# A change to a kernel

A Trainium2 kernel in raw Bass. Each change is traced through the code before it is run; then its result is given, and at the end why.

## The inputs

From the reference program:

~~~python
kernel_name = 'mk_seq_postln_d1_jaxref_r4_1a6f00'
~~~

The reference program's inputs, by name, type and shape:

~~~text
L0_attn_hidden_states: float32 [8, 512, 256]
L0_attn_Wq: float32 [256, 256]
L0_attn_Wk: float32 [256, 256]
L0_attn_fc1_w: float32 [16, 1]
L0_attn_fc1_b: float32 [16]
L0_attn_fc2_w: float32 [256, 16]
L0_attn_fc2_b: float32 [256]
L0_ffn_P_w: float32 [64, 256]
L0_ffn_U1: float32 [12, 64]
L0_ffn_U2: float32 [12, 64]
L0_ffn_U3: float32 [12, 64]
L0_ffn_W1: float32 [12, 256, 256]
L0_ffn_W2: float32 [12, 256, 256]
L0_ffn_b2: float32 [12, 256]
~~~

## The kernel

This version passes the check below. Parts that the changes do not touch are left out, as marked.

~~~python
from contextlib import ExitStack
import numpy as np
import concourse.bass as bass
from concourse import mybir
ALU = mybir.AluOpType
ACT = mybir.ActivationFunctionType
AX = mybir.AxisListType
ENGINE = mybir.EngineType
F32 = mybir.dt.float32
F16 = mybir.dt.float16
BF16 = mybir.dt.bfloat16
I32 = mybir.dt.int32
U32 = mybir.dt.uint32
P = 128
DIM = 256
NC = DIM // P
NSEQ, SEQ = 8, 512
TPS = SEQ // P
NT = NSEQ * TPS
INNER = 16
PAD = 32
NE = 12
NS = NE + 1
TOPK = 3
NR = 3
NM = 2
REC = 4
NREC = NE // TOPK
GROUPS = TPS * NM
EPS = 1e-5
# ... lines 31 to 34 left out
C_MASK = C_IDENT + P
C_TRI = C_MASK + P
C_PICK = C_TRI + GROUPS * NE
C_EVEC = C_PICK + GROUPS * NREC * REC
C_ONES = C_EVEC + 1
NCONST = C_ONES + 1
def shape_constants():
# ... lines 42 to 45 left out
    assert half == P
    c[:, C_COS:C_COS + SEQ] = np.cos(ang).T
    c[:, C_SIN:C_SIN + SEQ] = np.sin(ang).T
    c[:, C_IDENT:C_IDENT + P] = np.eye(P)
    q, k = np.arange(P)[:, None], np.arange(P)[None, :]
    c[:, C_MASK:C_MASK + P] = np.where(k > q, MASKED, 0.0)
    n = GROUPS * NE
    i, j = np.arange(n)[:, None], np.arange(n)[None, :]
# ... lines 54 to 63 stand in the diff
    return c
def build(nc, x, xT, wqkT, gate, fc2, p_w, uT, w1T, w2T, b2e, constb, constf, out):
    ctx = ExitStack()
    with ctx:
        def sb(name, shape, dt):
            return ctx.enter_context(nc.sbuf_tensor(name, shape, dt))
        def ps(name, shape, dt=F32):
            return ctx.enter_context(nc.psum_tensor(name, shape, dt))
        def sem(name):
            return ctx.enter_context(nc.semaphore(name))
        xs = sb("xs", [P, NT, DIM], F32)
        x1 = sb("x1", [P, TPS, DIM], F32)
        x1T = sb("x1T", [P, NT, 2, NC, P], F16)
        W = sb("W", [P, NM, NS, 2, NC * DIM], F16)
        xTb = sb("xTb", [P, 2, NC, SEQ], F32)
        wqk = sb("wqk", [P, NC, 4, P], F32)
# ... lines 80 to 86 stand in the diff
        uTs = sb("uTs", [64, NR * NE], F32)
        MT = sb("MT", [P, 2, NC, NR * NE], F16)
        MTf = sb("MTf", [P, NC, NR * NE], F32)
        qk = sb("qk", [P, 2, NC, SEQ], BF16)
        xcos = sb("xcos", [P, 2, NC, SEQ], BF16)
        xsin = sb("xsin", [P, 2, NC, SEQ], BF16)
        qkr = sb("qkr", [P, 2, NC, SEQ], BF16)
        expd = sb("expd", [P, 2, SEQ], BF16)
        o = sb("o", [P, 2, TPS], F32)
        hg = sb("hg", [P, TPS, PAD], F32)
        hgT = sb("hgT", [P, P], F32)
        stats = sb("stats", [P, TPS, 6], F32)
        mv = sb("mv", [P, TPS, 2], F32)
# ... lines 100 to 115 stand in the diff
        used = sb("used", [GROUPS * NE, 1], F32)
        usedb = sb("usedb", [GROUPS * NE, 1], BF16)
        rank = sb("rank", [GROUPS * NE, 1], F32)
        onehot = sb("onehot", [GROUPS * NE, GROUPS * NREC * REC], BF16)
        ids = sb("ids", [1, NT, NREC, NM, REC], I32)
        wtmp = sb("wtmp", [P, 2, NC * DIM], F32)
# ... lines 122 to 125 left out
        scale = sb("scale", [P, 3], F32)
        iscale = sb("iscale", [P, 3], F32)
        cscale = sb("cscale", [P, NR], F32)
        acc1 = sb("acc1", [P, 2, DIM], F32)
        hact = sb("hact", [P, 2, DIM], F32)
        hT = sb("hT", [P, 2, 2, NC, P], F16)
        st2 = sb("st2", [P, 2, 6], F32)
        mv2 = sb("mv2", [P, 2, 2], F32)
# ... lines 134 to 140 stand in the diff
        ld_w = sem("ld_w")
        proj_done = sem("proj_done")
        qk_copied = sem("qk_copied")
        rope_done = sem("rope_done")
        score_done = sem("score_done")
        exp_done = sem("exp_done")
# ... lines 147 to 157 stand in the diff
        z_done = sem("z_done")
        z_copied = sem("z_copied")
        ez_in = sem("ez_in")
        ez_done = sem("ez_done")
        mask_done = sem("mask_done")
        count_done = sem("count_done")
        used_done = sem("used_done")
        rank_done = sem("rank_done")
# ... lines 166 to 176 stand in the diff
        amaxa_done = sem("amaxa_done")
        scale_done = sem("scale_done")
# ... lines 179 to 184 stand in the diff
        pool_step = sem("pool_step")
        m1_done = sem("m1_done")
        m1_init = sem("m1_init")
        m1_free = sem("m1_free")
# ... lines 189 to 202 left out
        def const(col, n, rows=P):
            return cb[0:rows, col:col + n]
        def wait(eng, s, value):
            if not (isinstance(value, int) and value <= 0):
                eng.wait_ge(s, value)
        def hold(eng, s, value):
            eng.wait_ge(s, value)
# ... lines 210 to 220 stand in the diff
                step(t, t < NT, 1 <= t <= NT, t >= 2)
        def load_ids(engine, t):
            _, v = nc.values_load_multi_w_load_instructions(
                ids[0:1, t, 0, :, :].rearrange("p m r -> p (m r)"), engines=[engine], min_val=0, max_val=NE,
                skip_runtime_bounds_check_because="an id is a sum of one-hot entries times 1..12")
            return v[0:REC], v[REC:2 * REC]
        def further_groups(eng, engine, first, t, m, group):
# ... lines 228 to 242 left out
        def _(sp):
            def load_seq(b):
                wait(sp, proj_done, 4 * (b - 1) if not isinstance(b, int) or b > 1 else 0)
                parity = b % 2
                sp.dma_start(xTb[:, bass.ds(parity, 1), :, :].rearrange("p a c n -> p (a c) n"),
                             xT[bass.ds(b, 1), :, :, :].rearrange("a p c n -> p (a c) n")).then_inc(ld_seq, 16)
                sp.dma_start(xs[:, bass.ds(b * TPS, TPS), :],
                             x[bass.ds(b, 1), :, :, :].rearrange("a t p d -> p (a t) d")).then_inc(ld_seq, 16)
            load_seq(0)
            sp.dma_start(pws[:, :, :], p_w.rearrange("k (c p) -> k c p", c=NC)).then_inc(ld_const, 16)
            sp.dma_start(uTs[:, :], uT).then_inc(ld_const, 16)
            sp.dma_start(fc2s[:, :], fc2).then_inc(ld_const, 16)
            sp.dma_start(b2s[:, :], b2e).then_inc(ld_const, 16)
            sp.wait_ge(ld_seq, 32)
            load_seq(1)
            for m, w in ((0, w1T), (1, w2T)):
                sp.dma_start(Wf[:, m * NS + 1:(m + 1) * NS, :], w.rearrange("p e n -> p e n")).then_inc(ld_w, 16)
                sp.wait_ge(ld_w, 16 * (m + 1))
            with sp.Fori(2, NSEQ) as b:
                sp.wait_ge(ld_seq, 32 * b)
                load_seq(b)
            with sp.Fori(0, NT) as t:
                sp.wait_ge(y_done, t + 1)
                sp.dma_start(out[bass.ds(t, 1), :, :].rearrange("a p d -> p (a d)"),
                             xs[:, bass.ds(t, 1), :].rearrange("p a d -> p (a d)")).then_inc(stored, 16)
            sp.wait_ge(stored, 16 * NT)
        @block.gpsimd
        def _(pool):
            steps = [0]
            def link(ins):
                steps[0] += 1
                ins.then_inc(pool_step, 1)
                pool.wait_ge(pool_step, steps[0])
            pool.memset(minus_half[:, :], -0.5).then_inc(zero_done, 1)
            pool.memset(C[:, :, :, 0:1], 0.0).then_inc(zero_done, 1)
            pool.memset(C3[:, :, :], 0.0).then_inc(zero_done, 1)
# ... lines 279 to 295 stand in the diff
                    link(pool.tensor_copy(W[:, m, e, 0, :], tmp))
                    pool.tensor_tensor(W[:, m, e, 1, :], tmp, W[:, m, e, 0, :], ALU.subtract).then_inc(w_split, 1)
            base = steps[0]
            with pool.Fori(0, NT, 2) as t:
                for p in range(2):
                    hold(pool, mv2_done, t + p + 1)
                    pool.tensor_scalar(ve2[:, p:p + 1], mv2[:, p, 1:2], EPS, 0.0, ALU.add, ALU.add)\
                        .then_inc(pool_step, 1)
                    pool.wait_ge(pool_step, t + (base + p + 1))
                    pool.tensor_tensor(rstd2[:, p:p + 1], ve2[:, p:p + 1], minus_half[:, 0:1], ALU.pow)\
                        .then_inc(rstd2_done, 1)
        @block.scalar
        def _(act):
            act.dma_start(wqk[:, :, :, :], wqkT).then_inc(ld_const, 16)
# ... lines 310 to 348 stand in the diff
                p = t % 2
                if second:
                    act.wait_ge(hT_done, t)
                    act.activation(hT[:, 1 - p, 0, :, :].rearrange("p c n -> p (c n)"), bank[HT][:, 0:DIM], ACT.Copy,
                                   scale=ipow2[:, 0:1]).then_inc(hhi_done, 1)
                if first:
                    v, _ = load_ids(ENGINE.Activation, t)
                    act.wait_ge(m1_done, TOPK * t + 1)
                    b = MIX1[(TOPK * p) % 2]
                    act.activation(acc1[:, p, :], bank[b][:, 0:DIM], ACT.Copy,
                                   scale=C[:, t, 0, bass.ds(v[0], 1)])\
                        .then_inc(m1_init, 1)
                    act.wait_ge(m1_free, 2 * t + 4)
                    act.activation(hact[:, p, :], acc1[:, p, :], ACT.Gelu).then_inc(gelu_done, 1)
            act.wait_ge(ids_done, NSEQ)
            act.wait_ge(C_done, NSEQ)
            by_tile(ffn)
        @block.tensor
# ... lines 367 to 421 stand in the diff
                            pe.matmul(sc[:, 0:n], qkr[:, 0, c, t * P:(t + 1) * P], qkr[:, 1, c, 0:n],
# ... lines 423 to 457 stand in the diff
            mm.then_inc(M_done, 1)
            by_sequence(step)(pe)
            extras = pe.alloc_register("pe_extras")
            pe.reg_mov(extras, 0)
            def slot(where, lhs, m, e, s):
                k = 0
                for c in range(NC):
                    for hx, hw in ((0, 0), (0, 1), (1, 0)):
                        mm = pe.matmul(where[:, 0:DIM], lhs(hx, c),
# ... lines 467 to 469 left out
                mm.then_inc(s, 1)
# ... lines 471 to 480 left out
            def ffn(t, first, second, third):
# ... lines 482 to 493 left out
                if second:
                    pe.wait_ge(gelu_done, t)
                    pe.wait_ge(hlo_done, t)
                    for c in range(NC):
                        tr = pe.transpose(bank[HT][:, c * P:(c + 1) * P], hact[:, 1 - p, c * P:(c + 1) * P], identf[:, :])
                    tr.then_inc(hT_done, 1)
                if first:
                    v = loaded[t][0]
                    for j in range(TOPK):
                        if j < 2:
                            pe.wait_ge(m1_free, 2 * t + (j + 1))
                        else:
                            further(v, lambda hx, c: x1T[:, t, hx, c, :], 0, t)
# ... lines 507 to 513 stand in the diff
            def chain(s, per):
                count = [0, 0]
                def start(base):
                    count[0], count[1] = base, 0
                def link(ins, alone=False):
                    count[1] += 1
                    ins.then_inc(s, 1)
                    (hold if alone else wait)(*((dve, s, count[0] + count[1])))
                def end():
                    assert count[1] == per, count[1]
                return start, link, end
# ... lines 525 to 531 stand in the diff
                if not isinstance(b, int):
                    dve.wait_ge(score_done, TPS * b)
                cos = const(C_COS, SEQ).unsqueeze(1).to_broadcast([P, 4, SEQ])
                sin = const(C_SIN, SEQ).unsqueeze(1).to_broadcast([P, 4, SEQ])
                flat = [a[:, :, :, :].rearrange("p a c n -> p (a c) n") for a in (qk, xcos, xsin)]
                attn(dve.tensor_tensor(flat[1], flat[0], cos, ALU.mult))
                attn(dve.tensor_tensor(flat[2], flat[0], sin, ALU.mult))
# ... lines 539 to 580 stand in the diff
                        mx = dve.max(top8[:, g, :], zs[:, g, :])
                    route(mx, alone=True)
                    for g in range(n):
                        mi = dve.max_index(idx8[:, g, :], top8[:, g, :], zs[:, g, :])
                    route(mi)
                    dve.tensor_tensor(ez[:, :, :], zs[:, :, :], top8[:, :, 0:1].to_broadcast([P, n, NE]), ALU.subtract)\
                        .then_inc(ez_in, 1)
                    lanes = iota12[:, :].unsqueeze(1).to_broadcast([P, n, NE])
                    for j in range(TOPK):
# ... lines 590 to 636 stand in the diff
            for m in range(NM):
                dve.wait_ge(ld_w, 16 * (m + 1))
                dve.tensor_reduce(amax[:, m:m + 1], Wf[:, m * NS + 1:(m + 1) * NS, :], AX.XY, ALU.max,
# ... lines 640 to 642 left out
            setup(dve.tensor_scalar(pow2[:, :].bitcast(U32), amaxa[:, :].bitcast(U32), 0x7F800000, None,
                                    ALU.bitwise_and))
            setup(dve.reciprocal(ipow2[:, :], pow2[:, :]))
            setup(dve.tensor_scalar(scale[:, :], ipow2[:, :], 256.0, None, ALU.mult))
            setup(dve.tensor_scalar(iscale[:, :], pow2[:, :], 1.0 / 256.0, None, ALU.mult))
            setup(dve.memset(cscale[:, :], 1.0))
            setup(dve.tensor_copy(cscale[:, 0:1], iscale[:, 0:1]))
            setup(dve.tensor_tensor(cscale[:, 1:2], iscale[:, 1:2], pow2[:, 0:1], ALU.mult))
            dve.sem_inc(scale_done, 1)
            setup(dve.tensor_scalar(MTf[:, :, :], MTf[:, :, :], scale[:, 2:3], None, ALU.mult))
# ... lines 653 to 661 stand in the diff
                dve.scalar_tensor_tensor(sums, where[:, 0:DIM], C[:, t, m, bass.ds(e, 1)], sums, ALU.mult, ALU.add)\
                    .then_inc(s, 1)
            def further(first, sums, t, m):
# ... lines 665 to 674 left out
            def ffn(t, first, second, third):
# ... lines 676 to 678 left out
                if third:
                    u = t - 2
                    v = loaded.pop(u)[1]
                    sums = xs[:, u, :]
# ... lines 683 to 690 left out
                    dve.bn_stats(st2[:, p, :], sums).then_inc(dve_ffn, 1)
                    dve.wait_ge(dve_ffn, u + 1)
                    dve.bn_aggr(mv2[:, p, :], st2[:, p, :]).then_inc(mv2_done, 1)
                if second:
                    dve.wait_ge(hhi_done, t)
                    dve.scalar_tensor_tensor(hT[:, 1 - p, 1, :, :].rearrange("p c n -> p (c n)"), bank[HT][:, 0:DIM],
                                             ipow2[:, 0:1], hT[:, 1 - p, 0, :, :].rearrange("p c n -> p (c n)"),
                                             ALU.mult, ALU.subtract).then_inc(hlo_done, 1)
                if first:
                    v = loaded[t][0]
                    sums = acc1[:, p, :]
                    dve.wait_ge(m1_init, t + 1)
                    for j in (1, 2):
                        if j == 2:
                            dve.wait_ge(m1_free, 2 * t + 3)
                            further(v, sums, t, 0)
                        dve.wait_ge(m1_done, TOPK * t + (j + 1))
                        add_slot(sums, bank[MIX1[(TOPK * p + j) % 2]], t, 0, v[j], m1_free)
                if third:
                    dve.wait_ge(rstd2_done, u + 1)
                    dve.wait_ge(mv2_done, u + 1)
# ... lines 712 to 718 stand in the diff
    import ml_dtypes
    import concourse.bacc as _bacc
    from concourse import mybir as _mybir
# ... lines 722 to 731 stand in the diff
    b2e = np.zeros((P // PAD, PAD, DIM), np.float32)
    b2e[:, 1:NS] = a["L0_ffn_b2"]
    wqk = np.concatenate([a["L0_attn_Wq"], a["L0_attn_Wk"]]).T.reshape(NC, P, 4, P).transpose(1, 0, 2, 3)
    def experts(w):
        return w.transpose(2, 0, 1).reshape(NC, P, NE, DIM).transpose(1, 2, 0, 3).reshape(P, NE, NC * DIM)
    consts = np.zeros((P, P + NE), np.float32)
    consts[:, :P] = np.eye(P)
    consts[:, P:] = np.arange(NE)
    arrays = {
# ... lines 741 to 747 stand in the diff
        "w1T": experts(a["L0_ffn_W1"]),
        "w2T": experts(a["L0_ffn_W2"]),
        "b2e": b2e.reshape(P, DIM),
# ... lines 751 to 753 left out
    arrays = {"in_" + k: np.ascontiguousarray(v) for k, v in arrays.items()}
# ... lines 755 to 760 left out
~~~

## The check

Each version is built for the chip and then run in the instruction-level simulator with its race detector on. The run must end, and the outputs must be finite and agree with the reference within bounds. A version can fail by a data race, a semaphore race, a deadlock, NaN or inf, wrong values, a read of memory that it has not written, or a refusal by the build. The simulator fills memory that was never written with NaN and refuses most reads of bytes that still belong to an earlier tile.

## Change 1, to the kernel above

~~~diff
--- before.py
+++ after.py
@@ -54,10 +54,10 @@
     c[:n, C_TRI:C_TRI + n] = (i // NE == j // NE) & (i <= j)
     place = np.arange(NREC)[:, None] * TOPK + np.arange(REC)[None, :] + 1
     place[place > NE] = -1
-    pick = np.full((TPS, NM, NE, TPS, NREC, NM, REC), -1.0, np.float32)
+    pick = np.full((NM, TPS, NE, TPS, NREC, NM, REC), -1.0, np.float32)
     for t in range(TPS):
         for m in range(NM):
-            pick[t, m, :, t, :, m, :] = place
+            pick[m, t, :, t, :, m, :] = place
     c[:n, C_PICK:C_PICK + GROUPS * NREC * REC] = pick.reshape(n, -1)
     c[:n, C_EVEC] = np.arange(n) % NE + 1
     c[:, C_ONES] = 1
@@ -80,7 +80,7 @@
         cb = sb("cb", [P, NCONST], BF16)
         identf = sb("identf", [P, P], F32)
         iota12 = sb("iota12", [P, NE], F32)
-        gatew = sb("gatew", [P, 2, PAD], F32)
+        gatew = sb("gatew", [P, 2], F32)
         fc2s = sb("fc2s", [P, DIM], F32)
         b2s = sb("b2s", [P, DIM], F32)
         pws = sb("pws", [64, NC, P], F32)
@@ -100,16 +100,15 @@
         ve = sb("ve", [P, TPS], F32)
         rstd = sb("rstd", [P, TPS], F32)
         minus_half = sb("minus_half", [P, TPS], F32)
-        zs = sb("zs", [P, TPS * NR, NE], F32)
-        top8 = sb("top8", [P, TPS * NR, 8], F32)
-        idx8 = sb("idx8", [P, TPS * NR, 8], U32)
-        ez = sb("ez", [P, TPS * NR, NE], F32)
-        ez2 = sb("ez2", [P, TPS * NR, NE], F32)
-        picked = sb("picked", [P, 3, TPS * NR, NE], F32)
-        maskf = sb("maskf", [P, TPS * NR, NE], F32)
-        maskb = sb("maskb", [P, TPS, NM, NE], BF16)
-        esum = sb("esum", [P, TPS, NR], F32)
-        escale = sb("escale", [P, TPS, NR], F32)
+        zs = sb("zs", [P, NR * TPS, NE], F32)
+        top8 = sb("top8", [P, NR * TPS, 8], F32)
+        idx8 = sb("idx8", [P, NR * TPS, 8], U32)
+        ez = sb("ez", [P, NR * TPS, NE], F32)
+        ez2 = sb("ez2", [P, NR * TPS, NE], F32)
+        picked = sb("picked", [P, 3, NR * TPS, NE], BF16)
+        mask = sb("mask", [P, NR * TPS, NE], BF16)
+        esum = sb("esum", [P, NR, TPS], F32)
+        escale = sb("escale", [P, NR, TPS], F32)
         C = sb("C", [P, NT, NM, NS], F32)
         C3 = sb("C3", [P, TPS, PAD], F32)
         C3T = sb("C3T", [P, P], F32)
@@ -134,7 +133,8 @@
         ve2 = sb("ve2", [P, 2], F32)
         rstd2 = sb("rstd2", [P, 2], F32)
         bank = [ps(f"bank{i}", [P, 512]) for i in range(8)]
-        PROJ, SCORE, ROW, XPOSE, MISC = (0, 1), (2, 3), (4, 5), 6, 7
+        PROJ, SCORE, ROW, XPOSE, MISC = (0, 1), (2, 3), (4, 5), (6, 0), 7
+        Z = P
         MIX1, MIX2, EXTRA, HT = (0, 1), (2, 3), (4, 5), 6
         ld_const = sem("ld_const")
         ld_seq = sem("ld_seq")
@@ -147,11 +147,14 @@
         hg_done = sem("hg_done")
         hgT_done = sem("hgT_done")
         hgT_copied = sem("hgT_copied")
-        row_done = sem("row_done")
-        row_free = sem("row_free")
+        fc_done = sem("fc_done")
+        fc_added = sem("fc_added")
+        bias_done = sem("bias_done")
+        bias_added = sem("bias_added")
         mv_done = sem("mv_done")
         rstd_done = sem("rstd_done")
         x1_done = sem("x1_done")
+        xs_copied = sem("xs_copied")
         x1T_done = sem("x1T_done")
         x1hi_done = sem("x1hi_done")
         x1lo_done = sem("x1lo_done")
@@ -166,11 +169,14 @@
         onehot_done = sem("onehot_done")
         id_done = sem("id_done")
         ids_done = sem("ids_done")
+        esum_done = sem("esum_done")
+        rank_masked = sem("rank_masked")
+        recip_done = sem("recip_done")
+        escale_done = sem("escale_done")
         C3_done = sem("C3_done")
         C3T_done = sem("C3T_done")
         C3T_copied = sem("C3T_copied")
         C_done = sem("C_done")
-        xres_done = sem("xres_done")
         M_done = sem("M_done")
         MT_done = sem("MT_done")
         amax_done = sem("amax_done")
@@ -179,6 +185,7 @@
         w_split = sem("w_split")
         zero_done = sem("zero_done")
         dve_attn = sem("dve_attn")
+        dve_norm = sem("dve_norm")
         dve_route = sem("dve_route")
         dve_setup = sem("dve_setup")
         dve_ffn = sem("dve_ffn")
@@ -210,11 +217,13 @@
             if not isinstance(value, int):
                 eng.sem_inc(held, 1)
         def by_sequence(step):
+            step(0, True, False, False)
+            step(1, True, True, False)
             def run(eng):
-                step(0, True, False)
-                with eng.Fori(1, NSEQ) as b:
-                    step(b, True, True)
-                step(NSEQ, False, True)
+                with eng.Fori(2, NSEQ) as i:
+                    step(i, True, True, True)
+                step(NSEQ, False, True, True)
+                step(NSEQ + 1, False, False, True)
             return run
         def by_tile(step):
             for t in range(NT + 2):
@@ -279,17 +288,21 @@
             for m in range(NM):
                 pool.memset(Wf[:, m * NS, :], 0.0).then_inc(zero_done, 1)
             pool.wait_ge(zero_done, 5)
+            def norm(s):
+                pool.wait_ge(mv_done, s + 1)
+                if s:
+                    pool.wait_ge(x1_done, 2 * s)
+                link(pool.tensor_scalar(ve[:, :], mv[:, :, 1], EPS, 0.0, ALU.add, ALU.add))
+                pool.tensor_tensor(rstd[:, :], ve[:, :], minus_half[:, :], ALU.pow).then_inc(rstd_done, 1)
+            norm(0)
             pool.wait_ge(amax_done, 3)
             pool.partition_all_reduce(amaxa[:, :], amax[:, :], P, bass.bass_isa.ReduceOp.max).then_inc(amaxa_done, 1)
             pool.wait_ge(scale_done, 1)
             pieces = [(m, e) for m in range(NM) for e in range(1, NS)]
             per = len(pieces) // NSEQ
             for s in range(NSEQ):
-                pool.wait_ge(mv_done, TPS * (s + 1))
                 if s:
-                    pool.wait_ge(x1_done, TPS * s)
-                link(pool.tensor_scalar(ve[:, :], mv[:, :, 1], EPS, 0.0, ALU.add, ALU.add))
-                pool.tensor_tensor(rstd[:, :], ve[:, :], minus_half[:, :], ALU.pow).then_inc(rstd_done, 1)
+                    norm(s)
                 for i, (m, e) in enumerate(pieces[s * per:(s + 1) * per]):
                     tmp = wtmp[:, i % 2, :]
                     link(pool.tensor_scalar(tmp, Wf[:, m * NS + e, :], scale[:, m:m + 1], 0.0, ALU.mult, ALU.add))
@@ -310,39 +323,41 @@
             act.dma_start(cb[:, :], constb).then_inc(ld_const, 16)
             act.dma_start(identf[:, :], constf[:, 0:P]).then_inc(ld_const, 16)
             act.dma_start(iota12[:, :], constf[:, P:P + NE]).then_inc(ld_const, 16)
-            act.dma_start(gatew[:, :, :], gate).then_inc(ld_const, 16)
-            def step(b, attend, route):
-                s = b - 1
-                if route:
-                    act.wait_ge(hgT_done, s + 1)
-                    act.activation(hgT[:, :], bank[MISC][:, 0:P], ACT.Copy).then_inc(hgT_copied, 1)
+            act.dma_start(gatew[:, :], gate).then_inc(ld_const, 16)
+            def step(i, attend, norm, route):
+                if norm:
+                    act.wait_ge(hgT_done, i)
+                    act.activation(hgT[:, :], bank[XPOSE[0]][:, 0:P], ACT.Relu, bias=gatew[:, 1:2],
+                                   scale=gatew[:, 0:1]).then_inc(hgT_copied, 1)
                 if attend:
-                    if not isinstance(b, int):
-                        act.wait_ge(rope_done, b)
+                    if norm:
+                        act.wait_ge(rope_done, i)
                     for g in range(4):
-                        act.wait_ge(proj_done, 4 * b + (g + 1))
+                        act.wait_ge(proj_done, 4 * i + (g + 1))
                         act.activation(qk[:, g // 2, g % 2, :], bank[PROJ[g % 2]][:, :], ACT.Copy)\
                             .then_inc(qk_copied, 1)
                 if route:
+                    act.wait_ge(ez_in, i - 1)
+                    act.activation(ez2[:, :, :], ez[:, :, :], ACT.Exp).then_inc(ez_done, 1)
+                if attend:
+                    parity = i % 2
+                    if norm:
+                        act.wait_ge(hg_done, i)
                     for t in range(TPS):
-                        act.wait_ge(x1T_done, TPS * s + (t + 1))
-                        act.activation(x1T[:, bass.ds(TPS * s + t, 1), 0, :, :].rearrange("p a c n -> p (a c n)"),
-                                       bank[XPOSE][:, 0:DIM], ACT.Copy).then_inc(x1hi_done, 1)
-                if attend:
-                    if isinstance(b, int):
-                        parity = b % 2
-                    else:
-                        parity = b % 2
-                        act.wait_ge(hg_done, b)
-                    for t in range(TPS):
-                        act.wait_ge(score_done, TPS * b + (t + 1))
+                        act.wait_ge(score_done, TPS * i + (t + 1))
                         n = (t + 1) * P
                         act.activation(expd[:, t % 2, 0:n], bank[SCORE[t % 2]][:, 0:n], ACT.Exp, scale=float(DIM) ** -0.5,
                                        accum_out=o[:, bass.ds(parity, 1), t]).then_inc(exp_done, 1)
+                if norm:
+                    for h in range(2):
+                        act.wait_ge(x1T_done, 2 * (i - 1) + (h + 1))
+                        act.activation(x1T[:, bass.ds(TPS * (i - 1) + 2 * h, 2), 0, :, :].rearrange("p t c n -> p t (c n)"),
+                                       bank[XPOSE[h]][:, :].rearrange("p (t n) -> p t n", t=2), ACT.Copy)\
+                            .then_inc(x1hi_done, 1)
+                    act.wait_ge(x1_done, 2 * i)
+                    act.activation(xs[:, bass.ds(TPS * (i - 1), TPS), :], x1[:, :, :], ACT.Copy).then_inc(xs_copied, 1)
                 if route:
-                    act.wait_ge(ez_in, s + 1)
-                    act.activation(ez2[:, :, :], ez[:, :, :], ACT.Exp).then_inc(ez_done, 1)
-                    act.wait_ge(C3T_done, s + 1)
+                    act.wait_ge(C3T_done, i - 1)
                     act.activation(C3T[:, :], bank[MISC][:, 0:P], ACT.Copy).then_inc(C3T_copied, 1)
             by_sequence(step)(act)
             def ffn(t, first, second, third):
@@ -367,55 +382,73 @@
         def _(pe):
             pe.wait_ge(ld_const, 16 * 9)
             pe.wait_ge(ld_seq, 32)
-            def step(b, attend, route):
-                s = b - 1
+            def step(i, attend, norm, route):
+                a, s = i - 1, i - 2
                 def project(g):
                     if g == 0:
-                        pe.wait_ge(ld_seq, 32 * b + 32)
-                    if not (isinstance(b, int) and g < 2):
-                        pe.wait_ge(qk_copied, 4 * b + (g - 1))
+                        pe.wait_ge(ld_seq, 32 * i + 32)
+                        if route:
+                            pe.wait_ge(x1lo_done, 2 * (s + 1))
+                    if norm or g >= 2:
+                        pe.wait_ge(qk_copied, 4 * i + (g - 1))
                     for c in range(NC):
                         mm = pe.matmul(bank[PROJ[g % 2]][:, :], wqk[:, c, g, :],
-                                       xTb[:, bass.ds(b % 2, 1), c, :].rearrange("p a n -> p (a n)"),
+                                       xTb[:, bass.ds(i % 2, 1), c, :].rearrange("p a n -> p (a n)"),
                                        start=(c == 0), stop=(c == NC - 1))
                     mm.then_inc(proj_done, 1)
-                def rows(n, lhsT, rhs, t):
-                    pe.wait_ge(row_free, n + 1)
-                    lo, hi = PAD * t, PAD * (t + 1)
-                    pe.matmul(bank[ROW[t % 2]][:, 0:DIM], lhsT[lo:hi, :], rhs[lo:hi, :],
-                              start=True, stop=True).then_inc(row_done, 1)
+                def rows(n, lhsT, rhs, done):
+                    for t in range(TPS):
+                        lo, hi = PAD * t, PAD * (t + 1)
+                        if t >= 2:
+                            pe.wait_ge(done, TPS * n + (t - 1))
+                        pe.matmul(bank[ROW[t % 2]][:, t // 2 * DIM:(t // 2 + 1) * DIM], lhsT[lo:hi, :], rhs[lo:hi, :],
+                                  start=True, stop=True).then_inc(done, 1)
+                if norm:
+                    pe.wait_ge(hg_done, a + 1)
+                    if route:
+                        pe.wait_ge(x1lo_done, 2 * a)
+                    pe.transpose(bank[XPOSE[0]][:, 0:P], hg[:, :, :].rearrange("p t n -> p (t n)"), identf[:, :])\
+                        .then_inc(hgT_done, 1)
                 if route:
-                    pe.wait_ge(hg_done, s + 1)
-                    pe.wait_ge(C3T_copied, s + 1)
-                    pe.transpose(bank[MISC][:, 0:P], hg[:, :, :].rearrange("p t n -> p (t n)"), identf[:, :])\
-                        .then_inc(hgT_done, 1)
+                    pe.wait_ge(MT_done, 1)
+                    pe.wait_ge(x1lo_done, 2 * (s + 1))
+                    for t in range(TPS):
+                        zr = bank[MISC][:, Z + t * NR * NE:Z + (t + 1) * NR * NE]
+                        k = 0
+                        for c in range(NC):
+                            for hx, hm in ((0, 0), (0, 1), (1, 0)):
+                                mm = pe.matmul(zr, x1T[:, bass.ds(TPS * s + t, 1), hx, c, :].rearrange("p a n -> p (a n)"),
+                                               MT[:, hm, c, :], start=(k == 0), stop=(k == 5))
+                                k += 1
+                    mm.then_inc(z_done, 1)
                 if attend:
                     project(0)
-                if route:
-                    pe.wait_ge(hgT_copied, s + 1)
-                    for t in (0, 1):
-                        rows(2 * TPS * s + t, hgT, fc2s, t)
+                if norm:
+                    pe.wait_ge(hgT_copied, a + 1)
+                    pe.wait_ge(bias_added, 2 * a + 2)
+                    rows(a, hgT, fc2s, fc_done)
                 if attend:
                     project(1)
+                    project(2)
+                n = GROUPS * NE
                 if route:
-                    for t in (2, 3):
-                        rows(2 * TPS * s + t, hgT, fc2s, t)
+                    pe.wait_ge(mask_done, s + 1)
+                    pe.matmul(bank[MISC][0:n, 0:1], mask[:, 0:GROUPS, :].rearrange("p g e -> p (g e)"),
+                              const(C_ONES, 1), start=True, stop=True).then_inc(count_done, 1)
                 if attend:
-                    project(2)
                     project(3)
                 if route:
+                    pe.wait_ge(used_done, s + 1)
+                    pe.matmul(bank[MISC][0:n, 0:1], const(C_TRI, n, n), usedb[:, :], start=True, stop=True)\
+                        .then_inc(rank_done, 1)
+                    pe.wait_ge(onehot_done, s + 1)
+                    pe.matmul(bank[MISC][0:1, 0:P], const(C_EVEC, 1, n), onehot[:, :], start=True, stop=True)\
+                        .then_inc(id_done, 1)
+                if attend:
+                    pe.wait_ge(rope_done, i + 1)
                     for t in range(TPS):
-                        pe.wait_ge(x1_done, TPS * s + (t + 1))
-                        pe.wait_ge(x1lo_done, TPS * s + (t + 1))
-                        for c in range(NC):
-                            tr = pe.transpose(bank[XPOSE][:, c * P:(c + 1) * P],
-                                              x1[:, t, c * P:(c + 1) * P], identf[:, :])
-                        tr.then_inc(x1T_done, 1)
-                if attend:
-                    pe.wait_ge(rope_done, b + 1)
-                    for t in range(TPS):
-                        if not (isinstance(b, int) and t < 2):
-                            pe.wait_ge(exp_done, TPS * b + (t - 1))
+                        if norm or t >= 2:
+                            pe.wait_ge(exp_done, TPS * i + (t - 1))
                         n = (t + 1) * P
                         sc = bank[SCORE[t % 2]]
                         for c in range(NC):
@@ -423,35 +456,24 @@
                                       start=(c == 0), stop=False, skip_group_check=True)
                         pe.matmul(sc[:, t * P:n], const(C_IDENT, P), const(C_MASK, P),
                                   start=False, stop=True, skip_group_check=True).then_inc(score_done, 1)
+                if norm:
+                    for h in range(2):
+                        pe.wait_ge(x1_done, 2 * a + (h + 1))
+                        if h and attend:
+                            pe.wait_ge(qk_copied, 4 * i + 3)
+                        for t in range(2):
+                            for c in range(NC):
+                                tr = pe.transpose(bank[XPOSE[h]][:, t * DIM + c * P:t * DIM + (c + 1) * P],
+                                                  x1[:, 2 * h + t, c * P:(c + 1) * P], identf[:, :])
+                        tr.then_inc(x1T_done, 1)
                 if route:
-                    pe.wait_ge(MT_done, 1)
-                    pe.wait_ge(x1lo_done, TPS * s + (TPS + 1))
-                    for t in range(TPS):
-                        zr = bank[MISC][:, 128 + t * NR * NE:128 + (t + 1) * NR * NE]
-                        k = 0
-                        for c in range(NC):
-                            for hx, hm in ((0, 0), (0, 1), (1, 0)):
-                                mm = pe.matmul(zr, x1T[:, bass.ds(TPS * s + t, 1), hx, c, :].rearrange("p a n -> p (a n)"),
-                                               MT[:, hm, c, :], start=(k == 0), stop=(k == 5))
-                                k += 1
-                    mm.then_inc(z_done, 1)
-                    n = GROUPS * NE
-                    pe.wait_ge(mask_done, s + 1)
-                    pe.matmul(bank[MISC][0:n, 0:1], maskb[:, :, :, :].rearrange("p t m e -> p (t m e)"),
-                              const(C_ONES, 1), start=True, stop=True).then_inc(count_done, 1)
-                    pe.wait_ge(used_done, s + 1)
-                    pe.matmul(bank[MISC][0:n, 0:1], const(C_TRI, n, n), usedb[:, :], start=True, stop=True)\
-                        .then_inc(rank_done, 1)
-                    pe.wait_ge(onehot_done, s + 1)
-                    pe.matmul(bank[MISC][0:1, 0:P], const(C_EVEC, 1, n), onehot[:, :], start=True, stop=True)\
-                        .then_inc(id_done, 1)
+                    pe.wait_ge(C3_done, s + 1)
                     pe.wait_ge(ids_done, s + 1)
-                    pe.wait_ge(C3_done, s + 1)
                     pe.transpose(bank[MISC][:, 0:P], C3[:, :, :].rearrange("p t n -> p (t n)"), identf[:, :])\
                         .then_inc(C3T_done, 1)
-                    pe.wait_ge(C3T_copied, s + 2)
-                    for t in range(TPS):
-                        rows(2 * TPS * s + (TPS + t), C3T, b2s, t)
+                    pe.wait_ge(C3T_copied, s + 1)
+                    pe.wait_ge(fc_added, 2 * (s + 2) if norm else 2 * NSEQ)
+                    rows(s, C3T, b2s, bias_done)
             for c in range(NC):
                 mm = pe.matmul(bank[MISC][:, c * NR * NE:(c + 1) * NR * NE], pws[:, c, :], uTs[:, :],
                                start=True, stop=True)
@@ -507,7 +529,7 @@
                             pe.wait_ge(m1_init, t + 1)
                         slot(bank[MIX1[(TOPK * p + j) % 2]], lambda hx, c: x1T[:, t, hx, c, :], 0, v[j], m1_done)
             pe.wait_ge(w_split, NM * NE)
-            pe.wait_ge(row_free, 2 * TPS * NSEQ + 2)
+            pe.wait_ge(bias_added, 2 * NSEQ + 4)
             by_tile(ffn)
         @block.vector
         def _(dve):
@@ -525,7 +547,8 @@
             setup_start, setup, _ = chain(dve_setup, 0)
             setup_start(0)
             attn_start, attn, attn_end = chain(dve_attn, 2)
-            route_start, route, route_end = chain(dve_route, 18)
+            norm_start, norm_link, norm_end = chain(dve_norm, 1)
+            route_start, route, route_end = chain(dve_route, 6)
             def rope(b):
                 attn_start(2 * b)
                 dve.wait_ge(qk_copied, 4 * b + 4)
@@ -539,42 +562,25 @@
                 dve.tensor_tensor(qkr[:, :, 0, :], xcos[:, :, 0, :], xsin[:, :, 1, :], ALU.subtract)
                 dve.tensor_tensor(qkr[:, :, 1, :], xcos[:, :, 1, :], xsin[:, :, 0, :], ALU.add).then_inc(rope_done, 1)
                 attn_end()
-            def step(b, attend, do_route):
-                s = b - 1
+            def row_add(i, done, added):
+                for h in range(2):
+                    tiles = xs[:, bass.ds(TPS * i, TPS), :].rearrange("p (u v) d -> p v u d", v=2)[:, h, :, :]
+                    dve.wait_ge(done, TPS * i + (h + 3))
+                    dve.tensor_tensor(tiles, bank[ROW[h]][:, :].rearrange("p (u d) -> p u d", u=2), tiles, ALU.add)\
+                        .then_inc(added, 1)
+            def step(i, attend, norm, do_route):
+                a, s = i - 1, i - 2
+                n, m = NR * TPS, GROUPS * NE
+                if norm:
+                    norm_start(a)
+                    dve.wait_ge(exp_done, TPS * i)
+                    dve.tensor_copy(hg[:, :, :], o[:, bass.ds((i + 1) % 2, 1), :].rearrange("p a t -> p (a t)")
+                                    .unsqueeze(2).to_broadcast([P, TPS, PAD])).then_inc(hg_done, 1)
                 if do_route:
-                    route_start(18 * s)
-                    dve.wait_ge(exp_done, TPS * b)
-                    sums = o[:, bass.ds((b + 1) % 2, 1), :].rearrange("p a t -> p (a t)")\
-                        .unsqueeze(2).to_broadcast([P, TPS, PAD])
-                    w, bias = (gatew[:, i, :].unsqueeze(1).to_broadcast([P, TPS, PAD]) for i in (0, 1))
-                    route(dve.tensor_tensor(hg[:, :, :], sums, w, ALU.mult))
-                    route(dve.tensor_tensor(hg[:, :, :], hg[:, :, :], bias, ALU.add))
-                    dve.tensor_scalar(hg[:, :, :], hg[:, :, :], 0.0, None, ALU.max).then_inc(hg_done, 1)
-                    for t in range(TPS):
-                        xt = xs[:, bass.ds(TPS * s + t, 1), :].rearrange("p a d -> p (a d)")
-                        dve.wait_ge(row_done, 2 * TPS * s + (t + 1))
-                        dve.tensor_tensor(xt, bank[ROW[t % 2]][:, 0:DIM], xt, ALU.add).then_inc(row_free, 1)
-                        hold(dve, row_free, 2 * TPS * s + (t + 3))
-                        route(dve.bn_stats(stats[:, t, :], xt), alone=True)
-                        dve.bn_aggr(mv[:, t, :], stats[:, t, :]).then_inc(mv_done, 1)
-                if attend:
-                    rope(b)
-                if do_route:
-                    dve.wait_ge(mv_done, TPS * s + TPS)
-                    dve.wait_ge(rstd_done, s + 1)
-                    for t in range(TPS):
-                        xt = xs[:, bass.ds(TPS * s + t, 1), :].rearrange("p a d -> p (a d)")
-                        dve.tensor_scalar(x1[:, t, :], xt, mv[:, t, 0:1], rstd[:, t:t + 1], ALU.subtract, ALU.mult)\
-                            .then_inc(x1_done, 1)
-                    for t in range(TPS):
-                        dve.wait_ge(x1hi_done, TPS * s + (t + 1))
-                        tile = x1T[:, bass.ds(TPS * s + t, 1), :, :, :]
-                        dve.tensor_tensor(tile[:, :, 1, :, :].rearrange("p a c n -> p (a c n)"), bank[XPOSE][:, 0:DIM],
-                                          tile[:, :, 0, :, :].rearrange("p a c n -> p (a c n)"), ALU.subtract)\
-                            .then_inc(x1lo_done, 1)
-                    n = TPS * NR
+                    route_start(6 * s)
                     dve.wait_ge(z_done, s + 1)
-                    dve.tensor_scalar(zs[:, :, :].rearrange("p g e -> p (g e)"), bank[MISC][:, 128:128 + n * NE],
+                    dve.tensor_scalar(zs[:, :, :].rearrange("p (r t) e -> p t r e", r=NR),
+                                      bank[MISC][:, Z:Z + n * NE].rearrange("p (t r e) -> p t r e", t=TPS, r=NR),
                                       iscale[:, 2:3], None, ALU.mult).then_inc(z_copied, 1)
                     hold(dve, z_copied, s + 1)
                     for g in range(n):
@@ -590,47 +596,81 @@
                         pick = dve.tensor_tensor(picked[:, j, :, :], lanes, idx8[:, :, j:j + 1].to_broadcast([P, n, NE]),
                                                  ALU.is_equal)
                     route(pick)
-                    route(dve.tensor_tensor(maskf[:, :, :], picked[:, 0, :, :], picked[:, 1, :, :], ALU.add))
-                    route(dve.tensor_tensor(maskf[:, :, :], maskf[:, :, :], picked[:, 2, :, :], ALU.add))
-                    dve.tensor_copy(maskb[:, :, :, :], maskf[:, :, :].rearrange("p (t r) e -> p t r e", t=TPS)[:, :, 0:NM, :])\
-                        .then_inc(mask_done, 1)
-                    m = GROUPS * NE
+                    route(dve.tensor_tensor(mask[:, :, :], picked[:, 0, :, :], picked[:, 1, :, :], ALU.add))
+                    dve.tensor_tensor(mask[:, :, :], mask[:, :, :], picked[:, 2, :, :], ALU.add).then_inc(mask_done, 1)
+                if norm:
+                    row_add(a, fc_done, fc_added)
+                    hold(dve, fc_added, 2 * (a + 1))
+                    for t in range(TPS):
+                        xt = xs[:, bass.ds(TPS * a + t, 1), :].rearrange("p a d -> p (a d)")
+                        st = dve.bn_stats(stats[:, t, :], xt)
+                    norm_link(st, alone=True)
+                    for t in range(TPS):
+                        ag = dve.bn_aggr(mv[:, t, :], stats[:, t, :])
+                    ag.then_inc(mv_done, 1)
+                    norm_end()
+                if do_route:
                     dve.wait_ge(count_done, s + 1)
                     route(dve.tensor_scalar(used[:, :], bank[MISC][0:m, 0:1], 1.0, None, ALU.min))
                     dve.tensor_copy(usedb[:, :], used[:, :]).then_inc(used_done, 1)
+                    dve.wait_ge(ez_done, s + 1)
+                    dve.wait_ge(mask_done, s + 1)
+                    route(dve.tensor_tensor(ez2[:, :, :], ez2[:, :, :], mask[:, :, :], ALU.mult))
+                    dve.tensor_reduce(esum[:, :, :].rearrange("p r t -> p (r t)"), ez2[:, :, :], AX.X, ALU.add)\
+                        .then_inc(esum_done, 1)
                     dve.wait_ge(rank_done, s + 1)
-                    route(dve.tensor_tensor(rank[:, :], bank[MISC][0:m, 0:1], used[:, :], ALU.mult))
+                    dve.tensor_tensor(rank[:, :], bank[MISC][0:m, 0:1], used[:, :], ALU.mult)\
+                        .then_inc(rank_masked, 1)
+                    dve.wait_ge(esum_done, s + 1)
+                    dve.reciprocal(esum[:, :, :], esum[:, :, :]).then_inc(recip_done, 1)
+                    dve.wait_ge(rank_masked, s + 1)
                     dve.tensor_scalar(onehot[:, :], const(C_PICK, GROUPS * NREC * REC, m), rank[:, 0:1], None,
                                       ALU.is_equal).then_inc(onehot_done, 1)
-                    dve.wait_ge(ez_done, s + 1)
-                    route(dve.tensor_tensor(ez2[:, :, :], ez2[:, :, :], maskf[:, :, :], ALU.mult))
-                    route(dve.tensor_reduce(esum[:, :, :].rearrange("p t r -> p (t r)"), ez2[:, :, :], AX.X, ALU.add))
-                    route(dve.reciprocal(esum[:, :, :], esum[:, :, :]))
-                    route(dve.tensor_tensor(escale[:, :, :], esum[:, :, :],
-                                            cscale[:, :].unsqueeze(1).to_broadcast([P, TPS, NR]), ALU.mult))
-                    route(dve.tensor_tensor(ez[:, :, :], ez2[:, :, :],
-                                            escale[:, :, :].rearrange("p t r -> p (t r)").unsqueeze(2)
-                                            .to_broadcast([P, n, NE]), ALU.mult))
-                    weights = ez[:, :, :].rearrange("p (t r) e -> p t r e", t=TPS)
-                    dve.tensor_copy(C3[:, :, 1:NS], weights[:, :, NM, :]).then_inc(C3_done, 1)
+                    dve.wait_ge(recip_done, s + 1)
+                    dve.tensor_tensor(escale[:, :, :], esum[:, :, :], cscale[:, :].unsqueeze(2).to_broadcast([P, NR, TPS]),
+                                      ALU.mult).then_inc(escale_done, 1)
+                if attend:
+                    rope(i)
+                if norm:
+                    dve.wait_ge(rstd_done, a + 1)
+                    if do_route:
+                        dve.wait_ge(xs_copied, a)
+                    for t in range(TPS):
+                        xt = xs[:, bass.ds(TPS * a + t, 1), :].rearrange("p a d -> p (a d)")
+                        x1t = dve.tensor_scalar(x1[:, t, :], xt, mv[:, t, 0:1], rstd[:, t:t + 1], ALU.subtract, ALU.mult)
+                        if t % 2:
+                            x1t.then_inc(x1_done, 1)
+                if do_route:
+                    dve.wait_ge(escale_done, s + 1)
+                    weights = ez2[:, :, :].rearrange("p (r t) e -> p t r e", r=NR)
+                    scales = escale[:, :, :].rearrange("p r t -> p t r").unsqueeze(3).to_broadcast([P, TPS, NR, NE])
+                    dve.tensor_tensor(C3[:, :, 1:NS], weights[:, :, NM, :], scales[:, :, NM, :], ALU.mult)\
+                        .then_inc(C3_done, 1)
+                    for k in range(NM):
+                        ck = dve.tensor_tensor(C[:, bass.ds(TPS * s, TPS), k, 1:NS], weights[:, :, k, :],
+                                               scales[:, :, k, :], ALU.mult)
+                    ck.then_inc(C_done, 1)
                     dve.wait_ge(id_done, s + 1)
                     dve.tensor_copy(ids[0:1, bass.ds(TPS * s, TPS), :, :, :].rearrange("p t g m r -> p (t g m r)"),
                                     bank[MISC][0:1, 0:P]).then_inc(ids_done, 1)
-                    dve.tensor_copy(C[:, bass.ds(TPS * s, TPS), :, 1:NS], weights[:, :, 0:NM, :]).then_inc(C_done, 1)
-                    for t in range(TPS):
-                        xt = xs[:, bass.ds(TPS * s + t, 1), :].rearrange("p a d -> p (a d)")
-                        dve.wait_ge(row_done, 2 * TPS * s + (TPS + t + 1))
-                        dve.tensor_tensor(xt, bank[ROW[t % 2]][:, 0:DIM], x1[:, t, :], ALU.add).then_inc(row_free, 1)
+                if norm:
+                    for h in range(2):
+                        dve.wait_ge(x1hi_done, 2 * a + (h + 1))
+                        tiles = x1T[:, bass.ds(TPS * a + 2 * h, 2), :, :, :].rearrange("p t l c n -> p t l (c n)")
+                        dve.tensor_tensor(tiles[:, :, 1, :], bank[XPOSE[h]][:, :].rearrange("p (t n) -> p t n", t=2),
+                                          tiles[:, :, 0, :], ALU.subtract).then_inc(x1lo_done, 1)
+                if do_route:
+                    dve.wait_ge(xs_copied, s + 1)
+                    row_add(s, bias_done, bias_added)
                     route_end()
-            dve.sem_inc(row_free, 2)
+            dve.sem_inc(bias_added, 4)
             dve.sem_inc(m1_free, 2)
             dve.sem_inc(m2_free, 2)
             dve.sem_inc(ex_free, 1)
-            dve.sem_inc(x1lo_done, 1)
             dve.sem_inc(hlo_done, 1)
-            dve.sem_inc(C3T_copied, 1)
             dve.wait_ge(ld_const, 16 * 9)
-            step(0, True, False)
+            step(0, True, False, False)
+            step(1, True, True, False)
             dve.wait_ge(M_done, 1)
             setup(dve.tensor_copy(MTf[:, :, :].rearrange("p c n -> p (c n)"), bank[MISC][:, 0:NC * NR * NE]))
             dve.tensor_reduce(amax[:, 2:3], MTf[:, :, :], AX.XY, ALU.max, apply_absolute_value=True).then_inc(amax_done, 1)
@@ -653,9 +693,10 @@
             setup(dve.tensor_copy(MT[:, 0, :, :], MTf[:, :, :]))
             dve.tensor_tensor(MT[:, 1, :, :], MTf[:, :, :], MT[:, 0, :, :], ALU.subtract).then_inc(MT_done, 1)
             dve.wait_ge(zero_done, 5)
-            with dve.Fori(1, NSEQ) as b:
-                step(b, True, True)
-            step(NSEQ, False, True)
+            with dve.Fori(2, NSEQ) as i:
+                step(i, True, True, True)
+            step(NSEQ, False, True, True)
+            step(NSEQ + 1, False, False, True)
             extras = dve.alloc_register("dve_extras")
             dve.reg_mov(extras, 0)
             def add_slot(sums, where, t, m, e, s):
@@ -712,7 +753,7 @@
                     dve.tensor_scalar(xs[:, u, :], xs[:, u, :], mv2[:, p, 0:1], rstd2[:, p:p + 1], ALU.subtract, ALU.mult)\
                         .then_inc(y_done, 1)
             dve.wait_ge(C_done, NSEQ)
-            dve.wait_ge(row_free, 2 * TPS * NSEQ + 2)
+            dve.wait_ge(bias_added, 2 * NSEQ + 4)
             by_tile(ffn)
 _OUT = (NSEQ, SEQ, DIM)
 def kernel(**inputs):
@@ -722,10 +763,10 @@
     from concourse.bass_utils import run_bass_kernel_spmd as _run
     a = {k: np.asarray(v) for k, v in inputs.items()}
     x = a["L0_attn_hidden_states"]
-    gate = np.zeros((2, PAD), np.float32)
-    gate[0, :INNER] = a["L0_attn_fc1_w"][:, 0]
-    gate[1, :INNER] = a["L0_attn_fc1_b"]
-    gate[1, INNER] = 1
+    gate = np.zeros((P // PAD, PAD, 2), np.float32)
+    gate[:, :INNER, 0] = a["L0_attn_fc1_w"][:, 0]
+    gate[:, :INNER, 1] = a["L0_attn_fc1_b"]
+    gate[:, INNER, 1] = 1
     fc2 = np.zeros((P // PAD, PAD, DIM), np.float32)
     fc2[:, :INNER] = a["L0_attn_fc2_w"].T
     fc2[:, INNER] = a["L0_attn_fc2_b"]
@@ -741,7 +782,7 @@
         "x": x.reshape(NSEQ, TPS, P, DIM),
         "xT": x.reshape(NSEQ, SEQ, NC, P).transpose(0, 3, 2, 1),
         "wqkT": wqk,
-        "gate": np.broadcast_to(gate, (P, 2, PAD)),
+        "gate": gate.reshape(P, 2),
         "fc2": fc2.reshape(P, DIM),
         "p_w": a["L0_ffn_P_w"],
         "uT": np.concatenate([a["L0_ffn_U1"], a["L0_ffn_U2"], a["L0_ffn_U3"]]).T,
~~~

### Trace

1. Hunks in diff order.
 - `pick` rows go from (t, m, e) to (m, t, e).
 - `gatew` becomes [P, 2]. Routing tiles become (r t) ordered. `picked` becomes BF16. `maskf`/`maskb` merge into `mask`. `esum`/`escale` become [P, NR, TPS].
 - `XPOSE` becomes banks (6, 0), and `Z = P` is added.
 - `row_done`/`row_free` split into `fc_done`, `fc_added`, `bias_done`, `bias_added`. New semaphores are `xs_copied`, `esum_done`, `rank_masked`, `recip_done`, `escale_done`, `dve_norm`.
 - `by_sequence` becomes three stages: attend i, norm a=i-1, route s=i-2.
 - Pool gets `norm(s)`. The ACT, PE and DVE steps are reordered. `x1lo_done` and `C3T_copied` lose their initial 1. The final waits become `bias_added >= 2 * NSEQ + 4`. Host `gate` becomes [128, 2].

2. Layouts. `place` goes to `pick[m, t, :, t, :, m, :]`, so the row is (m·4+t)·12+e. `mask[:, 0:GROUPS, :]` has g = r·4+t, and its first 8 groups are r=0,1. The rows agree. `C_TRI` blocks are per 12 and `C_EVEC` is modulo 12, both independent of group order. z sits in PSUM as (t r e) and is written to `zs` through `"p (r t) e -> p t r e"`; both views are [128,4,3,12]. `scales[:, :, k, :]` and `weights[:, :, k, :]` are both [P,4,12], matching `C[:, .., k, 1:NS]`.

3. Gate. `hg` is now only o broadcast, so row 32t+n of its transpose is o[:, t]. Relu with per-partition scale w[n] and bias b[n] gives relu(o·w+b). Row 16 has scale 0 and bias 1; rows 17 to 31 give 0. The ScalarE form func(scale·in+bias) with [128,1] operands is legal in the Trainium skill's "ScalarE: Activation LUTs". Does ACT read `gatew` before its DMA lands? `act.wait_ge(hgT_done, i)` follows PE's `ld_const >= 16 * 9`, and 4 SP plus 5 ACT loads make 9. Ordered.

4. First trips, start-up.
 - PE issues the M matmuls into bank 7, then steps 0 and 1. Step 1 does not touch bank 7, since hgT moved to bank 6. M therefore survives until DVE reads it.
 - DVE step 1 needs `rstd_done >= 1` before setup runs. Pool's `norm(0)` stands before `pool.wait_ge(amax_done, 3)` and needs only `mv_done >= 1`. There is no cycle.
 - PE step 2 waits `MT_done`, which comes from DVE setup. Setup needs `amaxa_done`, reached by Pool after `norm(0)`.
 - Pool's `zero_done >= 5` covers `minus_half`.

5. `rope(1)` now has an int b, so `if not isinstance(b, int)` skips `score_done`. Can it overwrite `qkr` while PE still scores sequence 0? In step 1 DVE has already passed `dve.wait_ge(exp_done, TPS * i)` with value 4. The fourth exp follows ACT's `score_done >= 4`. The skipped wait is covered.

6. Middle trip i=4 (a=3, s=2), checked for a cycle.
 - DVE passes `exp_done` 16, and `hg_done` reaches 4.
 - PE needs `x1lo_done` 6 (step 3 left 2·3=6), transposes, does z, then project(0).
 - ACT gives `hgT_copied` 4. PE needs `bias_added` 2·3+2=8; the initial 4 plus two finished sequences gives 8.
 - PE does the fc rows, then projects 1 and 2. These need `qk_copied` 16 and 17, and ACT copies them behind `rope_done` 4 from the previous step.
 - Count needs `mask_done` 3, which DVE raises before its fc add. Project 3 needs only ACT.
 - DVE raises `used_done` before it waits `ez_done`. ACT's exp needs project 3 and `ez_in` 3, neither dependent on `used_done`.
 - Rank, onehot, id and rope follow. PE scores on `rope_done` 5. DVE does x1 on `rstd_done` 4 and `xs_copied` 3.
 - ACT finishes its exps, then x1hi, the xs copy and C3T. PE's C3 transpose needs `C3_done` and `ids_done`, both raised by DVE before its x1hi waits. Nothing closes a loop.

7. Rows and banks 4, 5. Tiles t and t+2 use different row tiles and the same bank. The Trainium skill's "PSUM — Partial Sum Buffer" calls simultaneous writes of that kind a collision. `if t >= 2: pe.wait_ge(done, TPS * n + (t - 1))` waits 4n+1 for t=2 and 4n+2 for t=3, so tile t-2 has completed. The start of t=2 clears bits but not the finished data in the other half. DVE waits 4n+3 for bank 4 and 4n+4 for bank 5, so it never reads a bank still to be written. Bias rows wait `fc_added` 2(s+2)=2i, exactly both adds of sequence a. The tile view `[:, h]` with v=2 selects t=h and h+2, matching the halves.

8. Banks 6 and 0. The hg transpose into bank 6 waits `x1lo_done` 2a. The x1 transposes with h=0 come after PE's `hgT_copied` wait. h=1 writes bank 0, last used by project(2), and `qk_copied >= 4 * i + 3` covers that copy. The next project(0) waits `x1lo_done` 2(s+1)=2(i-1), covering both halves. At i=8 there is no project, and the earlier `x1lo_done` 14 covers bank 0. ACT reads each bank before DVE through `x1hi_done`.

9. Bank 7. The z write follows the previous `C3T_copied`. Count follows `mask_done`, which is behind `z_copied`. Rank follows `used_done`, the id matmul follows `onehot_done` (behind `rank_masked`), and the C3 transpose follows `ids_done`. Every reader has finished before the next writer.

10. SBUF reuse on DVE. A same-engine read after write needs a wait on trn2.
 - `mask` final, `mask_done`, then the ez2 multiply: waited. `ez2` then reduce: inside `route`. `esum`, `recip`, `escale`, `rank`: each has its semaphore.
 - `stats`: `norm_link(st, alone=True)` follows the last of four FIFO bn_stats.
 - `mv` lost its direct wait. `rstd_done` a+1 comes after Pool's `mv_done` a+1, so it is ordered transitively.
 - `route` calls: mx, mi, pick, first mask add, used, ez2 multiply. That is 6, matching `chain(dve_route, 6)`; norm has 1.
 - `ez2` rewritten by ACT waits `ez_in`, issued after the previous C products on DVE's FIFO.

11. xs and x1. ACT's copy into xs waits `x1_done` 2i, after all four x1 reads of xs. DVE's bias add waits `xs_copied` s+1. The next x1 write waits `xs_copied` a, and PE's reads of x1 are covered by the previous `x1hi_done`. Pool's rewrite of `rstd` waits `x1_done` 2s. `o` with parity i%2 is rewritten only after `hg_done` i.

12. Last trips. At i=8, `fc_added` is 16 and `x1_done` 16. At i=9, PE waits `x1lo_done` 16 and uses `2 * NSEQ` for `fc_added`, which is reachable. `bias_added` ends at 4+16=20, equal to `2 * NSEQ + 4`. The FFN banks 0 to 6 are all drained by then.

13. Legality. `picked` and `mask` hold exact 0/1 values in BF16, and their adds are elementwise. The only changed reduction still goes to F32 `esum`. The zs write has three free dims; whether VectorE's scalar form takes them, the Trainium skill does not say directly, though it speaks of 3-D layouts. Tiles mostly shrink, so space is no concern.

14. Weighing. No fault was found. The riskiest new access is the x1 transpose into bank 0, shared with the projections. It is closed by `pe.wait_ge(qk_copied, 4 * i + 3)` on one side and `pe.wait_ge(x1lo_done, 2 * (s + 1))` on the other. The remaining doubt is the transitive ordering and builder rules on the three-dim view. A pass is forecast.

Verdict before the run: it passes the check (chance of passing: 84 in 100).

### Result

The version passed the check.

## Why change 1 passed

A near version failed with a data race:

~~~text
PsumBankConflict: PSUM bank conflict (core 0): Activation READ(bank7) and the earlier PE WRITE(bank7) both use PSUM bank 7, partitions 0-31, and nothing orders them: the earlier instruction is PE instruction #61 and engine Activation is only synchronized with PE instructions through #56.
Prior Instruction I-1540 :  PE Matmult out=[dt.float32@bank7_set+128:[[512, 128], [1, 36]]] in=[dt.float16@MT_set+108:[[144, 128], [1, 36]], dt.float16@x1T_set:R[PE_tmp_1537][[16384, 128], [1, 128]]] start_tensor_calc=False stop_tensor_calc=False tile_size=(128, 128) tile_position=(0, 0) 
[cut]
~~~

From that version to this one (the hunks that bear on the fault; 9 others are left out):

~~~diff
--- before.py
+++ after.py
@@ -135,6 +135,5 @@
         bank = [ps(f"bank{i}", [P, 512]) for i in range(8)]
         PROJ, SCORE, ROW, XPOSE, MISC = (0, 1), (2, 3), (4, 5), (6, 0), 7
-        HG, Z, C3S, COUNT, RANK, ID = 0, P, P + TPS * NR * NE, 400, 401, 0
-        assert C3S + P <= COUNT
+        Z = P
         MIX1, MIX2, EXTRA, HT = (0, 1), (2, 3), (4, 5), 6
         ld_const = sem("ld_const")
@@ -329,5 +328,5 @@
                 if norm:
                     act.wait_ge(hgT_done, i)
-                    act.activation(hgT[:, :], bank[MISC][:, HG:HG + P], ACT.Relu, bias=gatew[:, 1:2],
+                    act.activation(hgT[:, :], bank[XPOSE[0]][:, 0:P], ACT.Relu, bias=gatew[:, 1:2],
                                    scale=gatew[:, 0:1]).then_inc(hgT_copied, 1)
                 if attend:
@@ -407,7 +406,7 @@
                 if norm:
                     pe.wait_ge(hg_done, a + 1)
-                    if attend and route or not attend:
-                        pe.wait_ge(ids_done, a)
-                    pe.transpose(bank[MISC][:, HG:HG + P], hg[:, :, :].rearrange("p t n -> p (t n)"), identf[:, :])\
+                    if route:
+                        pe.wait_ge(x1lo_done, 2 * a)
+                    pe.transpose(bank[XPOSE[0]][:, 0:P], hg[:, :, :].rearrange("p t n -> p (t n)"), identf[:, :])\
                         .then_inc(hgT_done, 1)
                 if route:
~~~

The risk sits in PE's step: the hg transpose raises `hgT_done`, and PE goes straight on to the z matmuls into bank 7, with no wait on `hgT_copied` until later, before `rows(a, hgT, fc2s, fc_done)`.

In the near version the transpose also wrote `bank[MISC][:, HG:HG + P]`, so ACT's Relu read bank 7 while z was written there. The message fits exactly. Its write is at +128 (`Z = P`) with `MT_set+108`, which is 72+36, so hm=1, c=1. That is the fifth z matmul. PE #61 as the fifth makes #56 the transpose that `hgT_done` covers. The reader is not printed in full, but #56 pins it to the Relu. Separate columns did not help: the rule, from the PSUM page and the message, is bank × quadrant.

This version reads `bank[XPOSE[0]][:, 0:P]`, bank 6. `pe.wait_ge(x1lo_done, 2 * a)` keeps the transpose behind DVE's last read of that bank, and `pe.wait_ge(hgT_copied, a + 1)` comes before the next x1 transposes. Before change 1 the transpose did use bank 7, but `pe.wait_ge(hgT_copied, s + 1)` stood before z.

The trace in hindsight. The forecast was right. Steps 8 and 9 decided it: bank 6 is closed by `x1lo_done` 2a and the `hgT_copied` wait, and bank 7, after the start-up M matmuls that step 4 covers, holds only z, count, rank, id and C3, each written after the reader of the one before. Step 4 noted that hgT had moved to bank 6, but no step asked what would happen if z followed it in bank 7. The recounts hold: 4 plus 5 loads, `bias_added` 8 at i=4 and 20 at the end, six `route` links. Step 13 left the three-free-dim view of `zs` open without a rule; the pass settles that the build and simulator accept it, and settles nothing about the chip.

To carry over. When reordering PE work around a shared PSUM bank, check that every other engine's read of that bank × quadrant has been waited for before PE's next write there, even when the columns are disjoint.
